# A change to a kernel

A Trainium2 kernel in raw Bass. Each change is traced through the code before it is run; then its result is given, and at the end why.

## The inputs

The reference program's inputs, by name, type and shape:

~~~text
x: float32 [8, 256, 512]
ctx_2048: float32 [8, 256, 512]
mask_BxSxS2_ff0: float32 [8, 256, 256]
g_xattn: float32 [1]
g_ffn: float32 [1]
L0_xattn_wq: float32 [512, 512]
L0_xattn_bq: float32 [512]
L0_xattn_wk: float32 [512, 512]
L0_xattn_bk: float32 [512]
L0_xattn_wv: float32 [512, 512]
L0_xattn_bv: float32 [512]
L0_xattn_wo: float32 [512, 512]
L0_xattn_bo: float32 [512]
L0_ffn_w_gate: float32 [1408, 512]
L0_ffn_w_up: float32 [1408, 512]
L0_ffn_w_down: float32 [512, 1408]
L0_ffn_up_reorder_index: int32 [512]
L0_ffn_down_reorder_index: int32 [1408]
~~~

## The kernel

This version passes the check below. Parts that the changes do not touch are left out, as marked.

~~~python
from contextlib import ExitStack
import concourse.bass as bass
from concourse import mybir
F32 = mybir.dt.float32
BF16 = mybir.dt.bfloat16
FP16 = mybir.dt.float16
ALU = mybir.AluOpType
ACT = mybir.ActivationFunctionType
AX = mybir.AxisListType
P = 128
ROUND = 1.5 * 2.0**23
TWO20 = 2.0**20
M_LEAST = 2.0**14 * (1 + 2.0**-5)
# ... lines 14 to 17 left out
def need(eng, sem, count):
    if isinstance(count, int) and count <= 0:
        return
    eng.wait_ge(sem, count)
def need_alone(eng, passed, *waits):
    counts = [n if isinstance(n, int) else eng.to_reg(n) for _, n in waits]
    eng.wait_ge(*passed)
    for (sem, _), n in zip(waits, counts):
        need(eng, sem, n)
def build(nc, x, ctx_in, mask, g_xattn, g_ffn, wq, bq, wk, bk, wv, bv, wo, bo,
          w_gate, w_up, w_down, up_index, down_index, out):
    NB, N, C = x.shape
    L = ctx_in.shape[1]
    I = w_gate.shape[0]
    H = 16
    Dh = C // H
    NT = N // P
    CC = C // P
    IC = I // P
    LC = L // P
    HG = H // 4
    ISD = float(Dh) ** -0.5
    assert (NT, CC, LC, Dh, HG, SLOTS) == (2, 4, 2, 32, 4, H) and N == L == 256 and IC * P == I
    CHUNKS = [(0, 512), (512, 512), (1024, I - 1024)]
    NCH = len(CHUNKS)
    W_UNITS = 2 * IC + CC
    JOBS_W = 2 * IC + CC * NCH
    JOBS = NT + NT * NCH
    REP = 16 * 16
    assert JOBS_W % 2 == 0 and JOBS % 2 == 0
    with ExitStack() as stack:
# ... lines 49 to 52 left out
        wqT = sb("wqT", [P, CC, C], BF16)
        woT = sb("woT", [P, CC, C], BF16)
        wkT = sb("wkT", [P, CC, C])
        wvT = sb("wvT", [P, CC, C])
# ... lines 57 to 59 left out
        wo_scale = sb("wo_scale", [P, C])
        bo_row = sb("bo_row", [P, C])
        bv_row = sb("bv_row", [P, C])
# ... lines 63 to 76 left out
        index = sb("index", [P, IC], mybir.dt.int32)
        ident = sb("ident", [P, P])
        ident_h = sb("ident_h", [P, P], BF16)
# ... lines 80 to 83 left out
        c_in = sb("c_in", [P, NT, C])
        mask_sb = sb("mask_sb", [P, 2, NT, L])
        x_plus = sb("x_plus", [P, 2, NT, C])
        xq = sb("xq", [P, NT, C], BF16)
        turned = sb("turned", [P, IC * P], BF16)
# ... lines 89 to 94 left out
        v_sb = sb("v_sb", [P, 2, LC, C])
# ... lines 96 to 105 left out
        oT = sb("oT", [P, HG, N])
        rows = sb("rows", [P, NT, C])
        os_ = sb("os", [P, 3, NT])
        x2 = sb("x2", [P, NT, C])
# ... lines 110 to 113 left out
        x2s = sb("x2s", [P, 5, NT])
        x2T = sb("x2T", [P, CC, N], BF16)
        gate = sb("gate", [P, 2, 512])
        up = sb("up", [P, 2, 512])
        th = sb("th", [P, 512])
        t_sb = sb("t_sb", [P, NT, I])
        ts_ = sb("ts", [P, 4, NT])
# ... lines 121 to 127 stand in the diff
        y2 = qf[:, :, :].rearrange("p a b -> p (a b)")
        diag_w = th[:, 0:2 * P].rearrange("p (a b) -> p a b", a=2)
        up_h = up[:, :, :].rearrange("p a b -> p (a b)").bitcast(BF16)
        bank = [stack.enter_context(nc.psum_tensor(f"bank_{n}", [P, 512], F32))
                for n in ("s0", "s1", "t0", "t1", "o", "a", "g", "u")]
# ... lines 133 to 153 stand in the diff
            if w < 2 * IC:
# ... lines 155 to 161 stand in the diff
            width, j0 = unit_of(w)[3:]
            return [(j0 + k, off, n) for k, (off, n) in enumerate([(0, C)] if width == C else CHUNKS)]
# ... lines 164 to 167 left out
        def _(sp):
# ... lines 169 to 175 left out
            sp.wait_ge(s["wq_loaded"], 16)
            def step(b, par, A):
                if not A:
# ... lines 179 to 185 stand in the diff
                if isinstance(b, int) and b == 0:
                    sp.wait_ge(s["w8_ints"], 2)
                    sp.wait_ge(s["pro_turned"], 8)
# ... lines 189 to 203 left out
        def _(pool):
# ... lines 205 to 214 left out
            pool.wait_ge(s["pow_const"], 1)
# ... lines 216 to 229 stand in the diff
                B2 = b - 2
                for slot in range(SLOTS):
                    if A and slot == 0:
                        need_alone(pool, (s["pow_const"], 1), (s["x_moments"], b + 1))
# ... lines 234 to 244 stand in the diff
                        pool.tensor_tensor(rstd2[:, :], ve2[:, :], neg_half[:, :], ALU.pow).then_inc(s["x2_var"], 1)
                    if A and slot == 4:
                        if isinstance(b, int) and b == 0:
# ... lines 248 to 253 left out
                    if D and 6 <= slot < 6 + NT * NCH:
# ... lines 255 to 260 left out
                        pool.tensor_tensor(up[:, c % 2, 0:w], gate[:, c % 2, 0:w], up[:, c % 2, 0:w], ALU.mult).then_inc(s["gu_ready"], 1)
                    if D and slot in (13, 15):
                        t = (slot - 13) // 2
# ... lines 264 to 281 stand in the diff
                    pool.wait_ge(s["stored"], 16 * (b - 1))
                    pool.sem_inc(s["x2_free"], 1)
# ... lines 284 to 291 left out
        def _(act):
# ... lines 293 to 318 left out
            def step(b, par, A, NEW, OLD, D, W):
                B2 = b - 2
                def at_most(v, cap):
                    return min(v, cap) if isinstance(v, int) else v
                def mag_t(t, chunks):
                    act.wait_ge(s["t_scaled"], 8 * B2 + 4 * t + 4)
                    for k in chunks:
# ... lines 326 to 329 left out
                        act.activation(t_sb[:, t, off:off + w], t_sb[:, t, off:off + w], ACT.Copy,
                                       scale=ts_[:, 2, t:t + 1]).then_inc(s["mag_ready"], 1)
                def mag_x2(t):
                    act.wait_ge(s["x2_scaled"], 5 * B2 + 5)
                    act.wait_ge(s["q8_ready"], JOBS_W + JOBS * B2 + t - 1)
# ... lines 335 to 355 stand in the diff
                        need(act, s["q_stacked"], REP * b)
                        for o in range(2):
                            ins = act.activation(hi[:, 2 * hf + o, :], k_bank(W, hf)[:, o * L:(o + 1) * L], ACT.Identity,
                                                 bias=bk_col[:, 2 * hf + o:2 * hf + o + 1])
# ... lines 360 to 364 left out
                    if D and slot in (12, 14):
# ... lines 366 to 369 left out
                        else:
                            act.wait_ge(s["d_ps"], 1 + 2 * B2 + 1)
                        act.activation(turned[:, 8 * P:IC * P], half(U_BANK)[:, 0:(IC - 8) * P], ACT.Copy).then_inc(s["tT_out_act"], 1)
                    if D and slot in (10, 12):
# ... lines 374 to 391 stand in the diff
                        h = slot - LEAD if slot >= LEAD else slot + 4
                        hb = par if slot >= LEAD else 1 - par
# ... lines 394 to 408 left out
                    if OLD and slot % 4 == 1:
                        g = slot // 4
# ... lines 411 to 416 stand in the diff
                            act.wait_ge(s["tT_ps"], 1 + 2 * B2)
# ... lines 418 to 420 left out
                    if A and slot == 3:
                        act.wait_ge(s["x_scaled"], 5 * b + 5)
                        for t in range(NT):
# ... lines 424 to 431 stand in the diff
                        act.wait_ge(s["k_stacked"], REP * (b + 1))
# ... lines 433 to 470 left out
        def _(pe):
# ... lines 472 to 505 left out
            def step(b, par, A, NEW, OLD, D, W):
                B2 = b - 2
                def score(slot):
# ... lines 509 to 511 left out
                    need(pe, s["masked"], n - 1)
                    for t in range(NT):
# ... lines 514 to 519 stand in the diff
                    if NEW and slot == LEAD:
# ... lines 521 to 525 left out
                    if NEW if slot > LEAD else OLD:
                        pe.wait_ge(s["exped"], n)
                        need(pe, s["turned_out"], n - 2)
                        for lc in range(LC):
                            for t in range(NT):
# ... lines 531 to 536 stand in the diff
                        if g == 0:
                            pe.wait_ge(s["v_ready"], 2 * b)
# ... lines 539 to 541 left out
                        for lc in range(LC):
                            for j in range(4):
                                ins = pe.matmul(O_BANK[32 * j:32 * j + 32, 0:N],
# ... lines 545 to 573 stand in the diff
                        need(pe, s["sx_ready"], b)
# ... lines 575 to 589 left out
                    if A and slot in (2, 3):
# ... lines 591 to 595 left out
                        else:
                            pe.wait_ge(s["y_scaled"], 2 * (b - 1))
# ... lines 598 to 623 stand in the diff
                            for t in range(NT):
# ... lines 625 to 658 stand in the diff
                        if c6 == 0:
                            pe.wait_ge(s["x2T_ready"], b - 1)
                            if A:
                                pe.wait_ge(s["k_lo"], 2 * b + 2)
                        for bk_, wT, free, done in ((G_BANK, wgT, "g_ready", "g_ps"), (U_BANK, wuT, "u_ready", "u_ps")):
                            pe.wait_ge(s[free], 1 + 6 * B2 + c6)
                            for c in range(CC):
# ... lines 666 to 671 stand in the diff
                        if t == 0:
                            pe.wait_ge(s["g_ready"], 1 + 6 * (b - 1))
# ... lines 674 to 710 left out
        def _(dve):
# ... lines 712 to 746 left out
            for n, raw in enumerate((kk[:, 1], qq[:, 0])):
                dve.wait_ge(s["w8_rounded"], n + 1)
                dve.tensor_scalar((rows if n == 0 else x2)[:, :, :].rearrange("p t c -> p (t c)").bitcast(BF16),
# ... lines 750 to 760 stand in the diff
                    return min(v, cap) if isinstance(v, int) else v
                def q_scale(hf):
# ... lines 763 to 776 left out
                def q_low(hf):
                    dve.wait_ge(s["q_hi"], 2 * b + hf + 1)
                    for o in range(2):
                        c = 2 * hf + o
                        ins = dve.scalar_tensor_tensor(lo[:, c, :], qf[:, o, :], bq_col[:, c:c + 1], hi[:, c, :], ALU.add,
                                                       ALU.subtract)
                    ins.then_inc(s["q_lo"], 1)
                def v_out(lt):
# ... lines 785 to 810 stand in the diff
                    if NEW if slot >= LEAD else OLD:
                        hb = par if slot >= LEAD else 1 - par
                        masks = [(s["mask_loaded"], 16 * (b + 1))] if slot == LEAD else []
                        need_alone(dve, (s["consts"], 3), (s["scored"], n + 1), (s["turned_ps"], n - 1), *masks)
                        for t in range(NT):
                            ins = dve.tensor_tensor_reduce(prob[:, hp, t, :], S_BANK[hp][:, t * L:(t + 1) * L], mask_sb[:, hb, t, :],
                                                           -1.0, 3.4e38, ALU.add, ALU.min, neg_max[:, hp, t:t + 1])
                        ins.then_inc(s["masked"], 1)
# ... lines 819 to 841 stand in the diff
                        dve.tensor_scalar(turned[:, 0:2 * N], A_BANK[:, :], ROUND, None, ALU.subtract).then_inc(s["xT_out_dve"], 1)
                    if A and slot == 7:
# ... lines 844 to 853 left out
                    if OLD and slot in (14, 15):
                        t = slot - 14
                        if t == 0:
                            dve.wait_ge(s["exped"], 16 * b)
                            dve.reciprocal(rinv[:, :], row_sum[:, 1 - par, :]).then_inc(s["sums_inv"], 1)
# ... lines 859 to 865 stand in the diff
                    if OLD and slot == 15:
                        dve.wait_ge(s["o_scaled"], 4 * b - 2)
                        dve.tensor_scalar(os_[:, 1, :], os_[:, 0, :], 1.0 / 127.0, EPS_Q, ALU.mult, ALU.max).then_inc(s["o_scaled"], 1)
                        dve.wait_ge(s["o_scaled"], 4 * b - 1)
                        dve.reciprocal(os_[:, 2, :], os_[:, 1, :]).then_inc(s["o_scaled"], 1)
                    if D and 6 <= slot < 6 + NT * NCH:
                        c = slot - 6
                        t, (off, w) = c // NCH, CHUNKS[c % NCH]
                        dve.wait_ge(s["g_ps"], 6 * B2 + c + 1)
                        dve.wait_ge(s["t_ready"], 1 + 6 * B2 + max(c - 1, 0))
# ... lines 876 to 890 stand in the diff
                            dve.wait_ge(s["wf_scaled"], k0 + 1)
                            dve.tensor_scalar(wf_s[:, p2:p2 + 1], wf_max[:, p2:p2 + 1], 1.0 / 448.0, None, ALU.mult).then_inc(s["wf_scaled"], 1)
# ... lines 893 to 906 left out
                    if A and slot == 0:
# ... lines 908 to 914 left out
# ... lines 915 to 920 stand in the diff
# ... lines 921 to 927 left out
# ... lines 928 to 934 stand in the diff
                        ins.then_inc(s["x2_stats"], 1)
                        need_alone(dve, (s["consts"], 3), (s["x2_stats"], b - 1))
# ... lines 937 to 942 stand in the diff
                        ins.then_inc(s["x2_centred"], 1)
                        dve.wait_ge(s["x2_centred"], b - 1)
                        dve.tensor_reduce(x2s[:, 0, :], rows[:, :, :], AX.X, ALU.max, apply_absolute_value=True).then_inc(s["x2_scaled"], 1)
                        dve.wait_ge(s["x2_scaled"], 5 * B2 + 1)
                        dve.tensor_scalar(x2s[:, 1, :], x2s[:, 0, :], 1.0 / 448.0, None, ALU.mult).then_inc(s["x2_scaled"], 1)
# ... lines 948 to 950 left out
                        dve.tensor_scalar(x2s[:, 3, :], x2s[:, 2, :], TWO20, None, ALU.mult).then_inc(s["x2_scaled"], 1)
                        dve.wait_ge(s["x2_var"], 2 * (b - 1))
                        dve.tensor_tensor(x2s[:, 4, :], x2s[:, 1, :], rstd2[:, :], ALU.mult).then_inc(s["x2_scaled"], 1)
# ... lines 954 to 961 left out
                    if A and slot == 4:
                        need(dve, s["sx_ps"], b)
                        for t in range(NT):
# ... lines 965 to 974 stand in the diff
                        t_to_fp8(1, (0, 1) if slot == 12 else (2,))
                    if D and slot == 5 + NT * NCH:
# ... lines 977 to 984 stand in the diff
                        k0 = 8 * B2 + 4 * t
                        dve.tensor_reduce(ts_[:, 0, t:t + 1], t_sb[:, t, :], AX.X, ALU.max, apply_absolute_value=True).then_inc(s["t_scaled"], 1)
                        dve.wait_ge(s["t_scaled"], k0 + 1)
                        dve.tensor_scalar(ts_[:, 1, t:t + 1], ts_[:, 0, t:t + 1], 1.0 / 448.0, None, ALU.mult).then_inc(s["t_scaled"], 1)
                        dve.wait_ge(s["t_scaled"], k0 + 2)
# ... lines 990 to 995 stand in the diff
                        if t == 0:
                            dve.wait_ge(s["q_hi"], at_most(2 * (b + 1), 2 * NB))
# ... lines 998 to 1030 left out
~~~

## The check

Each version is built for the chip and then run in the instruction-level simulator with its race detector on. The run must end, and the outputs must be finite and agree with the reference within bounds. A version can fail by a data race, a semaphore race, a deadlock, NaN or inf, wrong values, a read of memory that it has not written, or a refusal by the build. The simulator fills memory that was never written with NaN and refuses most reads of bytes that still belong to an earlier tile.

## Change 1, to the kernel above

~~~diff
--- before.py
+++ after.py
@@ -121,7 +121,6 @@
         mag = sb("mag", [P, 2, 512])
         q8 = sb("q8", [P, NT * I], BF16)
         centred = q8[:, 0:2 * NT * C].bitcast(F32).rearrange("p (t c) -> p t c", t=NT)
-        ctxT = t_sb[:, 1, 0:CC * L].rearrange("p (c l) -> p c l", c=CC)
         neg_mean = xs[:, 5, :]
         xT = turned[:, 0:CC * N].rearrange("p (c n) -> p c n", c=CC)
         tT = turned[:, :].rearrange("p (c n) -> p c n", c=IC)
@@ -133,21 +132,22 @@
         S_BANK, T_BANK, O_BANK, A_BANK, G_BANK, U_BANK = bank[0:2], bank[2:4], bank[4], bank[5], bank[6], bank[7]
         def half(bk_):
             return bk_[:, :].bitcast(BF16)
-        names = """x_loaded ctx_loaded mask_loaded small_loaded row_loaded wq_loaded wk_loaded wv_loaded wo_loaded wf_loaded_0 wf_loaded_1 index_loaded
+        names = """x_loaded ctx_loaded mask_loaded small_loaded row_loaded wq_loaded wk_loaded wv_loaded wo_loaded wf_loaded_0 wf_loaded_1
+        wf_loaded_2 wf_loaded_3 index_loaded
         consts_zero consts pow_const bias_ready tanh_ready w8_scaled w8_rounded w8_ints pro_turned pro_out_act pro_out_dve
         wo_diag wo_bc wo_scale_ready wf_scaled wf_diag wf_turned wf_out_dve wf_out_act
         x_stats x_moments x_neg_mean x_var x_centred x_plus_ready x_scaled x_rounded xT_ps xT_out_dve xT_out_act x_diag sx_ps
         sx_ready ctxT_ps ctxT_ready k_ps k_hi k_lo q_ps q_scaled q_hi q_lo k_stacked q_stacked v_ps v_ready
         scored masked exped turned_ps turned_out pv_done oT_ready sums_inv
         o_ps o_normed o_scaled o_rounded oqT_ps oq_out_dve oq_out_act y_ps y_scaled x2_ready x2_stats x2_moments x2_var
-        x2_centred x2_scaled mag_ready mag_floored sum_ready q8_ready x2T_ps x2T_ready g_ps u_ps g_ready u_ready tanh_done
+        x2_centred x2_scaled mag_ready mag_floored pool_sum_ready sum_ready q8_ready x2T_ps x2T_ready g_ps u_ps g_ready u_ready tanh_done
         u_scaled gu_ready t_ready t_scaled tT_ps tT_out_dve tT_out_act d_ps y2_ready out_ready x2_free stored""".split()
         s = {n: sem(n) for n in names}
         block = stack.enter_context(nc.Block())
+        def ctxT(c):
+            return c_in[:, c % 2, (c // 2) * L:(c // 2 + 1) * L]
         def k_bank(W, hf):
             return A_BANK if W or hf == 0 else G_BANK
-        def v_bank(W, lt):
-            return A_BANK if W or lt == 1 else U_BANK
         def unit_of(w):
             if w < IC:
                 return wgT, wg_scale, w, C, w
@@ -155,7 +155,7 @@
                 return wuT, wu_scale, w - IC, C, w
             return wdT, wd_scale, w - 2 * IC, I, 2 * IC + NCH * (w - 2 * IC)
         def unit_raw(w):
-            return gate[:, w % 2, :] if w < 2 * IC else t_sb[:, 0, :]
+            return (gate, x2)[w % 4 // 2][:, w % 2, :] if w < 2 * IC else t_sb[:, w % 2, :]
         def unit_q(w):
             return up_h[:, (w % 2) * 1024:(w % 2) * 1024 + C] if w < 2 * IC else up_h[:, 0:I]
         def unit_jobs(w):
@@ -179,7 +179,7 @@
                     return
                 need_alone(sp, (s["wq_loaded"], 16), (s["x_plus_ready"], b), (s["x_centred"], b))
                 sp.dma_start(x_in[:, :, :], x[bass.ds(b, 1)].rearrange("o (t p) c -> p (o t) c", p=P)).then_inc(s["x_loaded"], 16)
-                need_alone(sp, (s["wq_loaded"], 16), (s["ctxT_ps"], 2 * b))
+                need_alone(sp, (s["wq_loaded"], 16), (s["v_ps"], 2 * b))
                 sp.dma_start(c_in[:, :, :], ctx_in[bass.ds(b, 1)].rearrange("o (t p) c -> p (o t) c", p=P)).then_inc(s["ctx_loaded"], 16)
                 need_alone(sp, (s["wq_loaded"], 16), (s["masked"], 16 * (b - 1)))
                 sp.dma_start(mask_sb[:, par, :, :], mask[bass.ds(b, 1)].rearrange("o (t p) l -> p (o t) l", p=P)).then_inc(s["mask_loaded"], 16)
@@ -216,14 +216,16 @@
             pool.wait_ge(s["index_loaded"], 16)
             def load_unit(w):
                 if w < 2 * IC:
-                    need(pool, s["q8_ready"], w - 1)
+                    need(pool, s["q8_ready"], w - 3)
+                    if w in (2, 3):
+                        pool.wait_ge(s["pro_turned"], 12)
                     src = w_gate if w < IC else w_up
                     c = w % IC
-                    pool.indirect_dma_start(unit_raw(w), None, src, bass.IndirectOffsetOnAxis(ap=index[:, c:c + 1], axis=0)).then_inc(s[f"wf_loaded_{w % 2}"], 16)
+                    pool.indirect_dma_start(unit_raw(w), None, src, bass.IndirectOffsetOnAxis(ap=index[:, c:c + 1], axis=0)).then_inc(s[f"wf_loaded_{w % 4}"], 16)
                 else:
-                    need(pool, s["q8_ready"], unit_of(w)[4] if w > 2 * IC else w - 1)
+                    pool.wait_ge(s["q8_ready"], unit_of(w - 1)[4] if w >= 2 * IC + 2 else w - 3)
                     r = w - 2 * IC
-                    pool.dma_start(unit_raw(w), w_down[r * P:(r + 1) * P, :]).then_inc(s[f"wf_loaded_{w % 2}"], 16)
+                    pool.dma_start(unit_raw(w), w_down[r * P:(r + 1) * P, :]).then_inc(s[f"wf_loaded_{w % 4}"], 16)
             load_unit(0)
             load_unit(1)
             def step(b, par, A, OLD, D, W):
@@ -234,11 +236,11 @@
                         pool.tensor_scalar(ve[:, :], mv[:, :, 1], EPS_LN, None, ALU.add).then_inc(s["x_var"], 1)
                         pool.wait_ge(s["x_var"], 2 * b + 1)
                         pool.tensor_tensor(rstd[:, :], ve[:, :], neg_half[:, :], ALU.pow).then_inc(s["x_var"], 1)
-                    if D and slot == 2:
+                    if D and slot == 1:
                         for t in range(NT):
                             pool.wait_ge(s["y_scaled"], 2 * B2 + t + 1)
                             pool.tensor_tensor(x2[:, t, :], x2[:, t, :], x_plus[:, par, t, :], ALU.add).then_inc(s["x2_ready"], 1)
-                    if D and slot == 3:
+                    if D and slot == 2:
                         need_alone(pool, (s["pow_const"], 1), (s["x2_moments"], b - 1))
                         pool.tensor_scalar(ve2[:, :], mv2[:, :, 1], EPS_LN, None, ALU.add).then_inc(s["x2_var"], 1)
                         pool.wait_ge(s["x2_var"], 2 * B2 + 1)
@@ -264,18 +266,21 @@
                         pool.wait_ge(s["y2_ready"], 1 + 2 * B2 + t + 1)
                         pool.tensor_tensor(x2[:, t, :], x2[:, t, :], y2, ALU.add).then_inc(s["out_ready"], 1)
                     for u in W and wf_steps(b, slot) or []:
-                        if 1 <= u <= 2 * IC:
+                        if u + 2 < 2 * IC + 2:
+                            load_unit(u + 2)
+                        elif u + 1 < W_UNITS:
+                            load_unit(u + 1)
+                        if 2 <= u <= 2 * IC and u % 2 == 0:
                             v = u - 1
                             need(pool, s["wf_turned"], v - 1)
                             pool.wait_ge(s["mag_ready"], v + 1)
                             m, raw = mag[:, v % 2, :], unit_raw(v)
                             pool.tensor_scalar(m, m, M_LEAST, None, ALU.max).then_inc(s["mag_floored"], 1)
-                            pool.wait_ge(s["mag_floored"], v + 1)
-                            pool.tensor_tensor(raw, m, raw, ALU.add).then_inc(s["sum_ready"], 1)
-                            pool.wait_ge(s["sum_ready"], v + 1)
+                            pool.wait_ge(s["mag_floored"], v // 2 + 1)
+                            pool.tensor_tensor(raw, m, raw, ALU.add).then_inc(s["pool_sum_ready"], 1)
+                            pool.wait_ge(s["pool_sum_ready"], v // 2 + 1)
+                            pool.wait_ge(s["q8_ready"], v)
                             pool.tensor_tensor(unit_q(v), m, raw, ALU.subtract).then_inc(s["q8_ready"], 1)
-                        if 2 <= u + 1 < W_UNITS:
-                            load_unit(u + 1)
                 if D:
                     pool.wait_ge(s["out_ready"], 1 + 2 * (b - 1))
                     pool.dma_start(out[bass.ds(b - 2, 1)].rearrange("o (t p) c -> p (o t) c", p=P), x2[:, :, :]).then_inc(s["stored"], 16)
@@ -335,21 +340,13 @@
                     act.activation(mag[:, t, :], rows[:, t, :], ACT.Abs, scale=x2s[:, 3, t:t + 1])
                     act.activation(rows[:, t, :], rows[:, t, :], ACT.Copy, scale=x2s[:, 2, t:t + 1]).then_inc(s["mag_ready"], 1)
                 for slot in range(SLOTS):
-                    if D and slot == 1:
-                        act.wait_ge(s["oqT_ps"], b - 1)
-                        act.wait_ge(s["d_ps"], 1 + 2 * B2)
-                        act.activation(turned[:, 2 * N:4 * N], U_BANK[:, :], ACT.Identity, bias=-ROUND).then_inc(s["oq_out_act"], 1)
                     if A and slot in (1, 2):
                         hf = slot - 1
                         act.wait_ge(s["ctxT_ps"], 2 * b + hf + 1)
-                        if hf == 0:
-                            need(act, s["v_ps"], 2 * b)
-                            if not (isinstance(b, int) and b < 2):
-                                act.wait_ge(s["q8_ready"], JOBS_W + JOBS * B2)
-                        act.activation(ctxT[:, 2 * hf:2 * hf + 2, :], A_BANK[:, :].rearrange("p (c l) -> p c l", c=2),
+                        act.activation(c_in[:, :, hf * L:(hf + 1) * L], A_BANK[:, :].rearrange("p (c l) -> p c l", c=2),
                                        ACT.Copy).then_inc(s["ctxT_ready"], 1)
                     if D and slot == 4:
-                        mag_x2(0)
+                        mag_x2(1)
                     if A and slot in (3, 4):
                         hf = slot - 3
                         act.wait_ge(s["k_ps"], 2 * b + hf + 1)
@@ -374,18 +371,6 @@
                         mag_t((slot - 10) // 2, (0, 1))
                     if D and slot in (11, 13):
                         mag_t((slot - 11) // 2, (2,))
-                    if D and slot == 0:
-                        act.wait_ge(s["o_scaled"], 4 * (b - 1))
-                        for t in range(NT):
-                            ins = act.activation(rows[:, t, :], rows[:, t, :], ACT.Identity, bias=ROUND,
-                                                 scale=os_[:, 2, t:t + 1])
-                        ins.then_inc(s["o_rounded"], 1)
-                    if D and 6 <= slot < 6 + NT * NCH:
-                        c = slot - 6
-                        t, w = c // NCH, CHUNKS[c % NCH][1]
-                        act.wait_ge(s["u_ps"], 1 + 6 * B2 + c + 1)
-                        act.wait_ge(s["t_ready"], 1 + 6 * B2 + max(c - 1, 0))
-                        act.activation(up[:, c % 2, 0:w], U_BANK[:, 0:w], ACT.Copy, scale=x2s[:, 4, t:t + 1]).then_inc(s["u_ready"], 1)
                     n = 16 * b + slot - LEAD
                     head_par = slot % 2
                     if NEW if slot >= LEAD else OLD:
@@ -411,6 +396,22 @@
                         act.wait_ge(s["pv_done"], 4 * (b - 1) + g + 1)
                         need(act, s["o_ps"], 2 * (b - 1))
                         act.activation(oT[:, g, :], O_BANK[:, 0:N], ACT.Copy).then_inc(s["oT_ready"], 1)
+                    if OLD and slot == 15:
+                        act.wait_ge(s["o_scaled"], 4 * b)
+                        for t in range(NT):
+                            ins = act.activation(rows[:, t, :], rows[:, t, :], ACT.Identity, bias=ROUND,
+                                                 scale=os_[:, 2, t:t + 1])
+                        ins.then_inc(s["o_rounded"], 1)
+                    if D and 6 <= slot < 6 + NT * NCH:
+                        c = slot - 6
+                        t, w = c // NCH, CHUNKS[c % NCH][1]
+                        act.wait_ge(s["u_ps"], 1 + 6 * B2 + c + 1)
+                        act.wait_ge(s["t_ready"], 1 + 6 * B2 + max(c - 1, 0))
+                        act.activation(up[:, c % 2, 0:w], U_BANK[:, 0:w], ACT.Copy, scale=x2s[:, 4, t:t + 1]).then_inc(s["u_ready"], 1)
+                    if D and slot == 0:
+                        act.wait_ge(s["oqT_ps"], b - 1)
+                        act.wait_ge(s["d_ps"], 1 + 2 * B2)
+                        act.activation(turned[:, 2 * N:4 * N], U_BANK[:, :], ACT.Identity, bias=-ROUND).then_inc(s["oq_out_act"], 1)
                     if A and slot == 1:
                         act.wait_ge(s["x_neg_mean"], b + 1)
                         if not (isinstance(b, int) and b < 2):
@@ -424,8 +425,8 @@
                             ins = act.activation(centred[:, t, :], centred[:, t, :], ACT.Identity,
                                                  bias=ROUND, scale=xs[:, 4, t:t + 1])
                         ins.then_inc(s["x_rounded"], 1)
-                    if D and slot == 4:
-                        mag_x2(1)
+                    if D and slot == 3:
+                        mag_x2(0)
                     if A and slot in (8, 9):
                         hf = slot - 8
                         act.wait_ge(s["q_scaled"], 2 * b + hf + 1)
@@ -514,6 +515,16 @@
                         ins = pe.matmul(S_BANK[slot % 2][:, t * L:(t + 1) * L], qq[:, hb, h, t * P:(t + 1) * P], kk[:, hb, h, :],
                                         start=(t == 0), stop=True, skip_group_check=True)
                     ins.then_inc(s["scored"], 1)
+                def project_q(hf):
+                    if hf == 0:
+                        pe.wait_ge(s["xT_out_act"], b + 1)
+                    else:
+                        pe.wait_ge(s["q_scaled"], 2 * b + 1)
+                    for o in range(2):
+                        for c in range(CC):
+                            ins = pe.matmul(A_BANK[:, o * N:(o + 1) * N], wqT[:, c, (2 * hf + o) * P:(2 * hf + o + 1) * P],
+                                            xT[:, c, :], start=(c == 0), stop=(c == CC - 1), skip_group_check=True)
+                    ins.then_inc(s["q_ps"], 1)
                 for slot in range(SLOTS):
                     n = 16 * b + slot - LEAD
                     hp = slot % 2
@@ -531,6 +542,23 @@
                                 ins = pe.transpose(T_BANK[1 - hp][:, lc * N + t * P:lc * N + (t + 1) * P],
                                                    prob[:, 1 - hp, t, lc * P:(lc + 1) * P], ident[:, :])
                         ins.then_inc(s["turned_ps"], 1)
+                    if D and slot == 0:
+                        pe.wait_ge(s["o_rounded"], b - 1)
+                        pe.wait_ge(s["y2_ready"], 1 + 2 * B2)
+                        pe.wait_ge(s["tT_out_act"], 1 + 2 * B2)
+                        for c in range(CC):
+                            for t in range(NT):
+                                ins = pe.transpose((G_BANK, U_BANK)[c // 2][:, (c % 2) * N + t * P:(c % 2) * N + (t + 1) * P],
+                                                   rows[:, t, c * P:(c + 1) * P], ident[:, :])
+                        ins.then_inc(s["oqT_ps"], 1)
+                    if D and slot == 1:
+                        pe.wait_ge(s["oq_out_dve"], b - 1)
+                        pe.wait_ge(s["oq_out_act"], b - 1)
+                        for t, bk_ in enumerate((U_BANK, G_BANK)):
+                            for c in range(CC):
+                                ins = pe.matmul(bk_[:, :], xT[:, c, t * P:(t + 1) * P], woT[:, c, :], start=(c == 0),
+                                                stop=(c == CC - 1))
+                            ins.then_inc(s["y_ps"], 1)
                     if OLD and slot % 4 == 1:
                         g = slot // 4
                         pe.wait_ge(s["turned_out"], 16 * (b - 1) + 4 * g + 4)
@@ -545,29 +573,20 @@
                                                 v_sb[:, 1 - par, lc, (4 * g + j) * Dh:(4 * g + j + 1) * Dh],
                                                 probT[:, j, lc, :], start=(lc == 0), stop=(lc == LC - 1), skip_group_check=True)
                         ins.then_inc(s["pv_done"], 1)
-                    if OLD and slot in (14, 15):
-                        t = slot - 14
-                        if t == 0:
-                            pe.wait_ge(s["oT_ready"], 4 * b)
-                            if A:
-                                pe.wait_ge(s["v_ready"], 2 * b + 2)
-                            else:
-                                pe.wait_ge(s["o_normed"], 2 * (b - 1))
+                    if OLD and slot == 14:
+                        pe.wait_ge(s["oT_ready"], 4 * b)
+                        if A:
+                            pe.wait_ge(s["v_ready"], 2 * b + 2)
                         else:
-                            pe.wait_ge(s["o_normed"], 2 * (b - 1) + 1)
-                        for g in range(HG):
-                            ins = pe.transpose(A_BANK[:, g * P:(g + 1) * P], oT[:, g, t * P:(t + 1) * P], ident[:, :])
-                        ins.then_inc(s["o_ps"], 1)
-                    if D and slot == 5:
-                        pe.wait_ge(s["q8_ready"], JOBS_W + JOBS * B2 + NT)
-                        pe.wait_ge(s["y_scaled"], 2 * (b - 1))
-                        if A:
-                            pe.wait_ge(s["v_ready"], 2 * b + 1)
-                        for c in range(CC):
-                            for t in range(NT):
-                                ins = pe.transpose(half(U_BANK)[:, c * N + t * P:c * N + (t + 1) * P],
-                                                   xq[:, t, c * P:(c + 1) * P], ident_h[:, :])
-                        ins.then_inc(s["x2T_ps"], 1)
+                            pe.wait_ge(s["o_normed"], 2 * (b - 1))
+                        for t, bk_ in enumerate((A_BANK, U_BANK)):
+                            if t == 1 and D:
+                                pe.wait_ge(s["tT_out_act"], 1 + 2 * (b - 1))
+                            elif t == 1:
+                                pe.wait_ge(s["wf_out_act"], W_UNITS)
+                            for g in range(HG):
+                                ins = pe.transpose(bk_[:, g * P:(g + 1) * P], oT[:, g, t * P:(t + 1) * P], ident[:, :])
+                            ins.then_inc(s["o_ps"], 1)
                     if A and slot == 6:
                         pe.wait_ge(s["x_diag"], b + 1)
                         need(pe, s["oT_ready"], 4 * (b - 1) + 2)
@@ -598,26 +617,23 @@
                         for o in range(2):
                             for c in range(CC):
                                 ins = pe.matmul(k_bank(W, hf)[:, o * L:(o + 1) * L], wkT[:, c, (2 * hf + o) * P:(2 * hf + o + 1) * P],
-                                                ctxT[:, c, :], start=(c == 0), stop=(c == CC - 1), skip_group_check=True)
+                                                ctxT(c), start=(c == 0), stop=(c == CC - 1), skip_group_check=True)
                         ins.then_inc(s["k_ps"], 1)
-                    if A and slot in (4, 9):
-                        lt = slot // 9
-                        if lt == 0 and W:
-                            pe.wait_ge(s["k_lo"], 2 * b + 2)
-                        elif lt == 0:
-                            pe.wait_ge(s["y_scaled"], 2 * (b - 1))
+                    if A and slot in (10, 11):
+                        lt = slot - 10
+                        if lt == 0:
+                            pe.wait_ge(s["q_scaled"], 2 * b + 2)
                         else:
-                            pe.wait_ge(s["q_scaled"], 2 * b + 2)
+                            pe.wait_ge(s["v_ready"], 2 * b + 1)
                         for c in range(CC):
-                            ins = pe.matmul(v_bank(W, lt)[:, :], ctxT[:, c, lt * P:(lt + 1) * P], wvT[:, c, :], start=(c == 0),
+                            ins = pe.matmul(A_BANK[:, :], ctxT(c)[:, lt * P:(lt + 1) * P], wvT[:, c, :], start=(c == 0),
                                             stop=(c == CC - 1))
                         ins.then_inc(s["v_ps"], 1)
                     if A and slot in (5, 6):
                         hf = slot - 5
                         if hf == 0:
                             pe.wait_ge(s["x_rounded"], b + 1)
-                            pe.wait_ge(s["k_lo"], 2 * b + 1)
-                            pe.wait_ge(s["v_ready"], 2 * b + 1)
+                            pe.wait_ge(s["k_lo"], 2 * b + (2 if W else 1))
                         else:
                             pe.wait_ge(s["xT_out_dve"], b + 1)
                         for c in range(2):
@@ -625,34 +641,16 @@
                                 ins = pe.transpose(A_BANK[:, c * N + t * P:c * N + (t + 1) * P],
                                                    centred[:, t, (2 * hf + c) * P:(2 * hf + c + 1) * P], ident[:, :])
                         ins.then_inc(s["xT_ps"], 1)
-                    if A and slot in (7, 8):
-                        hf = slot - 7
-                        if hf == 0:
-                            pe.wait_ge(s["xT_out_act"], b + 1)
-                        else:
-                            pe.wait_ge(s["q_scaled"], 2 * b + 1)
-                        for o in range(2):
-                            for c in range(CC):
-                                ins = pe.matmul(A_BANK[:, o * N:(o + 1) * N], wqT[:, c, (2 * hf + o) * P:(2 * hf + o + 1) * P],
-                                                xT[:, c, :], start=(c == 0), stop=(c == CC - 1), skip_group_check=True)
-                        ins.then_inc(s["q_ps"], 1)
-                    if D and slot == 0:
-                        pe.wait_ge(s["o_rounded"], b - 1)
-                        pe.wait_ge(s["y2_ready"], 1 + 2 * B2)
-                        pe.wait_ge(s["tT_out_act"], 1 + 2 * B2)
+                    if A and slot == 7:
+                        project_q(0)
+                    if D and slot == 5:
+                        pe.wait_ge(s["q8_ready"], JOBS_W + JOBS * B2 + NT)
+                        pe.wait_ge(s["y_scaled"], 2 * (b - 1))
                         for c in range(CC):
                             for t in range(NT):
-                                ins = pe.transpose((G_BANK, U_BANK)[c // 2][:, (c % 2) * N + t * P:(c % 2) * N + (t + 1) * P],
-                                                   rows[:, t, c * P:(c + 1) * P], ident[:, :])
-                        ins.then_inc(s["oqT_ps"], 1)
-                    if D and slot == 1:
-                        pe.wait_ge(s["oq_out_dve"], b - 1)
-                        pe.wait_ge(s["oq_out_act"], b - 1)
-                        for t, bk_ in enumerate((U_BANK, G_BANK)):
-                            for c in range(CC):
-                                ins = pe.matmul(bk_[:, :], xT[:, c, t * P:(t + 1) * P], woT[:, c, :], start=(c == 0),
-                                                stop=(c == CC - 1))
-                            ins.then_inc(s["y_ps"], 1)
+                                ins = pe.transpose(half(U_BANK)[:, c * N + t * P:c * N + (t + 1) * P],
+                                                   xq[:, t, c * P:(c + 1) * P], ident_h[:, :])
+                        ins.then_inc(s["x2T_ps"], 1)
                     if D and 5 <= slot < 5 + NT * NCH:
                         c6 = slot - 5
                         t, (off, w) = c6 // NCH, CHUNKS[c6 % NCH]
@@ -666,6 +664,8 @@
                                 ins = pe.matmul(bk_[:, 0:w], x2T[:, c, t * P:(t + 1) * P], wT[:, c, off:off + w], start=(c == 0),
                                                 stop=(c == CC - 1))
                             ins.then_inc(s[done], 1)
+                    if A and slot == 8:
+                        project_q(1)
                     if D and slot in (11, 13):
                         t = (slot - 11) // 2
                         pe.wait_ge(s["q8_ready"], JOBS_W + JOBS * B2 + NT + NCH * (t + 1))
@@ -750,11 +750,17 @@
                                   raw.rearrange("p h n -> p (h n)").bitcast(F32), ROUND, None, ALU.subtract).then_inc(s["w8_ints"], 1)
             for e in range(8, 12):
                 pro_evac(e)
-            def to_fp8(J_done, mag_, v, dst, w):
-                dve.wait_ge(s["mag_ready"], J_done)
-                dve.scalar_tensor_tensor(v, mag_[:, 0:w], M_LEAST, v, ALU.max, ALU.add).then_inc(s["sum_ready"], 1)
-                dve.wait_ge(s["sum_ready"], J_done)
-                dve.scalar_tensor_tensor(dst, mag_[:, 0:w], M_LEAST, v, ALU.max, ALU.subtract).then_inc(s["q8_ready"], 1)
+            def to_fp8(*jobs):
+                for J, m, v, dst, w in jobs:
+                    dve.wait_ge(s["mag_ready"], J + 1)
+                    dve.scalar_tensor_tensor(v, m[:, 0:w], M_LEAST, v, ALU.max, ALU.add).then_inc(s["sum_ready"], 1)
+                for J, m, v, dst, w in jobs:
+                    if isinstance(J, int) and J < 2 * IC:
+                        dve.wait_ge(s["sum_ready"], J // 2 + 1)
+                    else:
+                        dve.wait_ge(s["sum_ready"], J + 1 - IC)
+                    need(dve, s["q8_ready"], J)
+                    dve.scalar_tensor_tensor(dst, m[:, 0:w], M_LEAST, v, ALU.max, ALU.subtract).then_inc(s["q8_ready"], 1)
             def step(b, par, A, NEW, OLD, D, W):
                 B2 = b - 2
                 def at_most(v, cap):
@@ -785,26 +791,22 @@
                     dve.wait_ge(s["v_ps"], 2 * b + lt + 1)
                     if lt == 0:
                         need(dve, s["pv_done"], 4 * (b - 1))
-                    dve.tensor_tensor(v_sb[:, par, lt, :], v_bank(W, lt)[:, :], bv_row[:, :], ALU.add).then_inc(s["v_ready"], 1)
+                    dve.tensor_tensor(v_sb[:, par, lt, :], A_BANK[:, :], bv_row[:, :], ALU.add).then_inc(s["v_ready"], 1)
                 def t_chunk(c):
                     t, (off, w) = c // NCH, CHUNKS[c % NCH]
                     dve.wait_ge(s["tanh_done"], 6 * B2 + c + 1)
                     dve.wait_ge(s["gu_ready"], 6 * B2 + c + 1)
                     if c == 0:
                         dve.wait_ge(s["q8_ready"], JOBS_W + JOBS * B2)
-                    if c == NCH:
-                        dve.wait_ge(s["v_ps"], at_most(2 * (b + 1), 2 * NB))
                     dve.scalar_tensor_tensor(t_sb[:, t, off:off + w], th[:, 0:w], 1.0, up[:, c % 2, 0:w], ALU.add,
                                              ALU.mult).then_inc(s["t_ready"], 1)
                 def t_to_fp8(t, chunks):
                     if t == 0 and 0 in chunks:
                         dve.wait_ge(s["xT_ps"], at_most(2 * (b + 1), 2 * NB))
                         dve.wait_ge(s["tT_ps"], 1 + 2 * B2)
-                    for k in chunks:
-                        off, w = CHUNKS[k]
-                        J = NT + NCH * t + k
-                        to_fp8(JOBS_W + JOBS * B2 + J + 1, mag[:, J % 2, :], t_sb[:, t, off:off + w],
-                               q8[:, t * I + off:t * I + off + w], w)
+                    to_fp8(*[(JOBS_W + JOBS * B2 + NT + NCH * t + k, mag[:, (NT + NCH * t + k) % 2, :],
+                              t_sb[:, t, off:off + w], q8[:, t * I + off:t * I + off + w], w)
+                             for k, (off, w) in enumerate(CHUNKS) if k in chunks])
                 for slot in range(SLOTS):
                     n = 16 * b + slot - LEAD
                     hp = slot % 2
@@ -819,23 +821,12 @@
                     if A and slot == 9:
                         q_low(0)
                         q_scale(1)
-                    if D and slot == 1:
-                        dve.wait_ge(s["oqT_ps"], b - 1)
-                        dve.wait_ge(s["d_ps"], 1 + 2 * B2)
-                        dve.tensor_scalar(turned[:, 0:2 * N], G_BANK[:, :], ROUND, None, ALU.subtract).then_inc(s["oq_out_dve"], 1)
-                    if D and slot == 2:
-                        for t, bk_ in enumerate((U_BANK, G_BANK)):
-                            dve.wait_ge(s["y_ps"], 2 * B2 + t + 1)
-                            if t == 0:
-                                dve.wait_ge(s["x2_free"], 1 + B2)
-                            dve.scalar_tensor_tensor(x2[:, t, :], bk_[:, :], os_[:, 1, t:t + 1], wo_scale[:, :], ALU.mult,
-                                                     ALU.mult).then_inc(s["y_scaled"], 1)
                     if D and slot == 5:
                         dve.wait_ge(s["x2T_ps"], b - 1)
                         dve.wait_ge(s["u_ps"], 1 + 6 * B2)
                         dve.tensor_copy(x2T[:, :, :].rearrange("p c n -> p (c n)"), half(U_BANK)).then_inc(s["x2T_ready"], 1)
-                    if A and slot == 10:
-                        v_out(1)
+                    if A and slot in (11, 12):
+                        v_out(slot - 11)
                     if A and slot == 6:
                         dve.wait_ge(s["xT_ps"], 2 * b + 1)
                         need(dve, s["y_ps"], 2 * (b - 1))
@@ -859,7 +850,7 @@
                             dve.wait_ge(s["sums_inv"], b)
                         dve.wait_ge(s["o_ps"], 2 * (b - 1) + t + 1)
                         dve.tensor_tensor(rows[:, t, :].rearrange("p (h d) -> p h d", h=H),
-                                          A_BANK[:, :].rearrange("p (h d) -> p h d", h=H),
+                                          (A_BANK, U_BANK)[t][:, :].rearrange("p (h d) -> p h d", h=H),
                                           rinv[:, t * H:(t + 1) * H].unsqueeze(2).to_broadcast([P, H, Dh]), ALU.mult).then_inc(s["o_normed"], 1)
                         dve.wait_ge(s["o_normed"], 2 * (b - 1) + t + 1)
                         dve.tensor_reduce(os_[:, 0, t:t + 1], rows[:, t, :], AX.X, ALU.max, apply_absolute_value=True).then_inc(s["o_scaled"], 1)
@@ -876,15 +867,14 @@
                         dve.scalar_tensor_tensor(gate[:, c % 2, 0:w], G_BANK[:, 0:w], x2s[:, 4, t:t + 1], wg_scale[:, off:off + w],
                                                  ALU.mult, ALU.mult).then_inc(s["g_ready"], 1)
                     for u in W and wf_steps(b, slot) or []:
-                        if 2 * IC < u <= W_UNITS:
+                        if 1 <= u <= W_UNITS and (u - 1 >= 2 * IC or u % 2 == 1):
                             v = u - 1
-                            dve.wait_ge(s["wf_turned"], v)
-                            dve.wait_ge(s["q8_ready"], 2 * IC)
+                            need(dve, s["wf_turned"], v if v >= 2 * IC else v - 1)
                             for J, off, w in unit_jobs(v):
-                                to_fp8(J + 1, mag[:, J % 2, :], unit_raw(v)[:, off:off + w], unit_q(v)[:, off:off + w], w)
+                                to_fp8((J, mag[:, J % 2, :], unit_raw(v)[:, off:off + w], unit_q(v)[:, off:off + w], w))
                         if u < W_UNITS:
                             p2, k0 = u % 2, 4 * u
-                            dve.wait_ge(s[f"wf_loaded_{p2}"], 16 * (u // 2 + 1))
+                            dve.wait_ge(s[f"wf_loaded_{u % 4}"], 16 * (u // 4 + 1))
                             need(dve, s["wf_turned"], u - 1)
                             dve.tensor_reduce(wf_max[:, p2:p2 + 1], unit_raw(u)[:, 0:unit_of(u)[3]], AX.X, ALU.max,
                                               apply_absolute_value=True).then_inc(s["wf_scaled"], 1)
@@ -915,6 +905,17 @@
                         ins.then_inc(s["x_moments"], 1)
                         dve.wait_ge(s["x_moments"], b + 1)
                         dve.tensor_scalar(neg_mean[:, :], mv[:, :, 0], -1.0, None, ALU.mult).then_inc(s["x_neg_mean"], 1)
+                    if D and slot == 0:
+                        dve.wait_ge(s["oqT_ps"], b - 1)
+                        dve.wait_ge(s["d_ps"], 1 + 2 * B2)
+                        dve.tensor_scalar(turned[:, 0:2 * N], G_BANK[:, :], ROUND, None, ALU.subtract).then_inc(s["oq_out_dve"], 1)
+                    if D and slot == 1:
+                        for t, bk_ in enumerate((U_BANK, G_BANK)):
+                            dve.wait_ge(s["y_ps"], 2 * B2 + t + 1)
+                            if t == 0:
+                                dve.wait_ge(s["x2_free"], 1 + B2)
+                            dve.scalar_tensor_tensor(x2[:, t, :], bk_[:, :], os_[:, 1, t:t + 1], wo_scale[:, :], ALU.mult,
+                                                     ALU.mult).then_inc(s["y_scaled"], 1)
                     if A and slot == 2:
                         dve.wait_ge(s["x_centred"], b + 1)
                         dve.wait_ge(s["x_var"], 2 * b + 2)
@@ -928,7 +929,7 @@
                         dve.tensor_scalar(xs[:, 1, :], xs[:, 2, :], ISD, None, ALU.mult).then_inc(s["x_scaled"], 1)
                         dve.wait_ge(s["x_scaled"], 5 * b + 4)
                         dve.tensor_tensor(xs[:, 4, :], xs[:, 3, :], rstd[:, :], ALU.mult).then_inc(s["x_scaled"], 1)
-                    if D and slot == 3:
+                    if D and slot == 2:
                         dve.wait_ge(s["x2_ready"], 2 * (b - 1))
                         for t in range(NT):
                             ins = dve.bn_stats(stats2[:, t, :], x2[:, t, :])
@@ -937,6 +938,7 @@
                         for t in range(NT):
                             ins = dve.bn_aggr(mv2[:, t, :], stats2[:, t, :])
                         ins.then_inc(s["x2_moments"], 1)
+                    if D and slot == 3:
                         dve.wait_ge(s["x2_moments"], b - 1)
                         for t in range(NT):
                             ins = dve.tensor_scalar(rows[:, t, :], x2[:, t, :], mv2[:, t, 0:1], None, ALU.subtract)
@@ -965,10 +967,7 @@
                             ins = dve.tensor_scalar(diag[:, t, :], ident[:, :], xs[:, 1, t:t + 1], None, ALU.mult)
                         ins.then_inc(s["x_diag"], 1)
                     if D and slot == 4:
-                        for t in range(NT):
-                            to_fp8(JOBS_W + JOBS * B2 + t + 1, mag[:, t, :], rows[:, t, :], xq[:, t, :], C)
-                    if A and slot == 4:
-                        v_out(0)
+                        to_fp8(*[(JOBS_W + JOBS * B2 + t, mag[:, t, :], rows[:, t, :], xq[:, t, :], C) for t in range(NT)])
                     if D and slot in (10, 11):
                         t_to_fp8(0, (0, 1) if slot == 10 else (2,))
                     if D and slot in (12, 13):
@@ -977,8 +976,6 @@
                         t_chunk(NT * NCH - 1)
                     if A and slot == 8:
                         q_scale(0)
-                    if A and slot == 9:
-                        q_low(1)
                     if D and slot in (9, 11):
                         t = (slot - 9) // 2
                         dve.wait_ge(s["t_ready"], 1 + 6 * B2 + NCH * (t + 1))
@@ -990,6 +987,8 @@
                         dve.reciprocal(ts_[:, 2, t:t + 1], ts_[:, 1, t:t + 1]).then_inc(s["t_scaled"], 1)
                         dve.wait_ge(s["t_scaled"], k0 + 3)
                         dve.tensor_scalar(ts_[:, 3, t:t + 1], ts_[:, 2, t:t + 1], TWO20, None, ALU.mult).then_inc(s["t_scaled"], 1)
+                    if A and slot == 9:
+                        q_low(1)
                     if D and slot in (13, 15):
                         t = (slot - 13) // 2
                         dve.wait_ge(s["d_ps"], 1 + 2 * B2 + t + 1)
~~~

### Trace

1. The hunks, in order:
 - The `ctxT` view of `t_sb[:,1]` goes. Semaphores `wf_loaded_2`, `wf_loaded_3` and `pool_sum_ready` are added. `ctxT(c)` now views `c_in`, and `v_bank` goes.
 - `unit_raw` rotates over four buffers for w < 2*IC (gate 0, gate 1, x2 0, x2 1), then over `t_sb[:, w % 2]`.
 - SP's `c_in` reload waits on `v_ps`.
 - `load_unit` gets new waits and `wf_loaded_{w % 4}`.
 - Pool's x2 add moves to slot 1 and the x2 variance to slot 2.
 - Pool's unit loop prefetches at u+2 or u+1 and quantises odd units only.
 - ACT: ctxT goes to `c_in`; `mag_x2`, o rounding and u scaling move.
 - PE: `project_q`, the oqT and y work and x2T move; o transposes use A_BANK and U_BANK; v moves to slots 10 and 11.
 - DVE: `to_fp8` takes a list; even units below 2*IC and all later ones run here; oq, y scaling, x2 moments and `v_out` move.

2. `ctxT(c)`: ACT writes `c_in[:, :, hf*L:(hf+1)*L]` from two bank halves. For hf=0 chunks 0 and 1 land at [0, 0:256] and [1, 0:256]; for hf=1 chunks 2 and 3 land at [0, 256:512] and [1, 256:512]. `c_in[:, c % 2, (c//2)*L:...]` reads c=3 at [1, 256:512], so the mapping agrees. Does SP reload too early? It waits `v_ps` 2*b, which follows the last reader of `ctxT`, the v matmuls. That closes it.

3. Sum counts. DVE handles J = 0, 2, 4, ... below 2*IC and waits `J // 2 + 1`: 1, 2, 3. After IC such sums, job 2*IC waits `J + 1 - IC` = IC+1. That agrees. Pool's v = 1, 3 wait `v // 2 + 1` = 1, 2 on `mag_floored` and `pool_sum_ready`, each raised once per odd unit. Could `q8_ready` be raised out of order by two engines? Each waits `q8_ready` for its own J or v before its final instruction, so the increments form a chain.

4. Multi-job `to_fp8`: x2 rows run J, J+1 with `mag[:, 0]` and `mag[:, 1]`; both sums come first, then both subtractions. `mag_x2(1)` waits only for count base + 0, which the earlier jobs supply, so there is no cycle. Chunks (0, 1) also use two different mag halves.

5. O rounding: ACT waits `o_scaled` 4*b in slot 15 of OLD. At step b DVE adds two reductions, one max and one reciprocal, four in all, reaching 4(b-1)+4. Agreement.

6. Pool's prefetch, first trips. Before the steps, units 0 and 1 are loaded. At u=0 `u + 2 < 2 * IC + 2` holds and unit 2 goes into x2[0] after `pro_turned` 12, so the prologue use of x2 as integers is over. At u=1 unit 3 is loaded. At u=2 unit 4 reuses gate 0 after `q8_ready` 1, meaning unit 0 is finished. At a middle trip u=10, unit 12 waits 9, meaning unit 8 is finished. The rotation of four holds, and `16 * (u // 4 + 1)` gives 16, 16, 16, 16, 32.

7. Last trips. The branch is `if u + 2 < 2 * IC + 2: load_unit(u + 2)`, `elif u + 1 < W_UNITS: load_unit(u + 1)`, with W_UNITS = 2*IC + 4.
 - u = 2*IC-2: loads 2*IC into `t_sb[:,0]`.
 - u = 2*IC-1: u+2 = 2*IC+1, below 2*IC+2, so it loads 2*IC+1 into `t_sb[:,1]`.
 - u = 2*IC: u+2 = 2*IC+2 fails the test; u+1 = 2*IC+1 is below 2*IC+4, so it loads 2*IC+1 a second time.
 - u = 2*IC+1: loads 2*IC+2; u = 2*IC+2: loads 2*IC+3; u = 2*IC+3: nothing.
 Is u = 2*IC ever visited? The Pool loop needs it for v = 2*IC-1, and DVE needs the same u to measure unit 2*IC. `wf_steps` is left out, but the loops' own ranges require it.

8. Is the second load harmless because it is ordered? For w = 2*IC+1 the wait is `q8_ready` of `w - 3` = 2*IC-2, the same count that the first load waited for, and it is already reached. At u = 2*IC-1, odd, Pool quantises nothing between the two. So both DMAs may be in flight, each writing all of `t_sb[:, 1, :]`. The Trainium skill's DMA page says two DMAs through the same queue are not ordered in completion; only the completion semaphore orders them, and nothing waits on it here.

9. Do readers wait for the second copy? DVE at u = 2*IC+1 waits `wf_loaded_{u % 4}` for `16 * (u // 4 + 1)`, the number of distinct units of that residue. The first load alone is meant to supply the last 16. The second adds 16 that no line awaits: the next unit of the residue would be 2*IC+5, which does not exist. So `tensor_reduce(... unit_raw(u) ...)`, and then the in-place sum of `to_fp8` on `unit_raw(v)`, are not ordered against the second DMA's write to the same bytes. Pool issues that DMA before its v = 2*IC-1, but issuing is not landing.

10. The same fact touches the semaphore: two DMAs in flight raise one `wf_loaded`, and +1 steps of both can meet the wait together. That is the semaphore side of the same fault. The overlapping writes of the two DMAs to `t_sb[:,1]` come earlier, before DVE's wait.

11. Remaining places. `load_unit(2*IC+2)` waits `unit_of(2*IC+1)[4]`, the first job of that unit, so unit 2*IC is finished with buffer 0. The second o transpose goes to U_BANK after `tT_out_act` 1+2(b-1) or `wf_out_act` W_UNITS, and DVE reads `(A_BANK, U_BANK)[t]`; the D-step oqT into U_BANK comes after `o_rounded`, hence after `o_normed`. The v banks are all A_BANK, with slot 11 waiting `v_ready` 2*b+1. These hold as printed.

12. Weighing: the doubled load of unit 2*IC+1 happens on every schedule and leaves a DMA write on `t_sb[:,1]` unordered with the first DMA and with DVE's accesses. A data race is the expected first report; a semaphore race on `wf_loaded` is the nearest alternative, and wrong values would follow only if the late copy overwrote the sums.

Verdict before the run: it fails with a data race (chance of passing: 7 in 100).

### Result

The version failed with a data race.

~~~text
RaceCondition: Single-core race (core 0)
WRITE(t_sb) without proper synchronization with prior op WRITE(t_sb) that updates wf_loaded_3 to 96, but this WRITE only waited on wf_loaded_3 >= 80. Both are SDMA packets (numbered per (queue, engine) ring, over the whole run, in the order their producers registered them): prior is packets on SWDGE queue 0 (qPoolDynamic) engines 0,1,2,3,4,5,6,7,8,9,10,11,12,13,14,15 (#23 on engine 0); current is packets on SWDGE queue 0 (qPoolDynamic) engines 0,1,2,3,4,5,6,7,8,9,10,11,12,13,14,15 (#24 on engine 0): same ring (engine 0), but no packet from #23 up to (not including) #24 carries DMB or WB, and a [cut]
Prior Instruction I-490 :  PL DMACopy wait:S[q8_ready]>=20 out=[dt.float32@t_sb_set+1408:[[2816, 128], [1, 1408]]] in=[dt.float32@in_L0_ffn_w_down_dram_set+180224:[[1408, 128], [1, 1408]]] queue=qPoolDynamic mode=Copy oob_is_err=True cce_op=AluOpType.bypass single_packet=False ant_dge_precooked=False  update:S[wf_loaded_3]+=16
Current Instruction I-492 :  PL DMACopy wait:S[q8_ready]>=20 out=[dt.float32@t_sb_set+1408:[[2816, 128], [1, 1408]]] in=[dt.float32@in_L0_ffn_w_down_dram_set+180224:[[1408, 128], [1, 1408]]] queue=qPoolDynamic mode=Copy oob_is_err=True cce_op=AluOpType.bypass single_packet=False ant_dge_precooked=False  update:S[wf_loaded_3]+=16
~~~

## Trying a fix

Steps 7 and 8 found this: I-490 and I-492 are the two loads of unit 23 (IC = 11), both behind `q8_ready` >= 20; the prior raises `wf_loaded_3` to 96, the second waited only for 80. The message is cut. The `elif` must skip u = 2*IC.

~~~diff
--- before.py
+++ after.py
@@ -269,5 +269,5 @@
                         if u + 2 < 2 * IC + 2:
                             load_unit(u + 2)
-                        elif u + 1 < W_UNITS:
+                        elif 2 * IC < u < W_UNITS - 1:
                             load_unit(u + 1)
                         if 2 <= u <= 2 * IC and u % 2 == 0:
~~~

Each unit is now loaded once: u = 20 and 21 load units 22 and 23, u = 22 none, u = 23 and 24 load 24 and 25. `wf_loaded_3` ends at 96, the count DVE awaits, and no load is lost, so no wait starves. The remaining risk is a second fault in the moved bank and buffer reuse, partly behind left-out waits, which the early stop would have hidden. Chance of passing: 77 in 100.

The patched version passed the check.

The pass confirms the cause: with u = 22 loading nothing, each unit is loaded once and the double write is gone. The patch cures the fault. It adds no wait, and the dropped load only repeated unit 23. That each `u` is visited once and in order rests on `wf_steps`, which is left out. The pass also bears on the moved bank and buffer reuse, though no hunk was tested alone, and the patched version was not run on a chip.

## Why change 1 failed

The deciding rule comes from the DMA page of the Trainium skill: a shared queue or ring does not order two DMAs' writes; a wait on the first one's full completion count does. Before the change a single `load_unit(u + 1)` in the loop named each unit from 2 on once.

The result on a chip could be wrong (not run): increments of both copies can satisfy DVE's wait before either has fully landed, and a late second copy can overwrite DVE's in-place sum in `unit_raw(v)`.

The trace in hindsight. The forecast of a data race was right. Step 7 decided it by running the last trips, and step 8 followed both loads to one `q8_ready` count. Step 7 inferred the visit to u = 2*IC although `wf_steps` is left out; the second DMA in the message settles that. The semaphore side in step 10 was not reported separately; the patched version lacks it, since unit 23 is loaded once there. Step 12 is too narrow where it says that wrong values follow only from a late copy over the sums: a wait met early by the mixed increments of step 10 would also let DVE read bytes that have not landed.

To carry over. When a prefetch loop changes its distance partway, list the units loaded around the switch and check that none is skipped or repeated. A repeat is safe if it waits for the first load's full count and the readers wait for the repeat as well.
